# Residual input of the final layer norm: carried through the tensor engine's accumulation and evacuated by the scalar engine, in `shares_and_finish`

A Trainium2 kernel in raw Bass, reviewed for correctness before it was run.

## The reference

~~~python
import numpy as np
import jax
import jax.numpy as jnp
def _softmax(x, axis=-1):
    return jax.nn.softmax(x, axis=axis)
def _gelu(x):
    return jax.nn.gelu(x, approximate=True)
def _silu(x):
    return jax.nn.silu(x)
def _sigmoid(x):
    return jax.nn.sigmoid(x)
def _layernorm(x, axis=-1, eps=1e-05):
    m = jnp.mean(x, axis=axis, keepdims=True)
    v = jnp.var(x, axis=axis, keepdims=True)
    return (x - m) / jnp.sqrt(v + eps)
def _scatter_add(tgt, idx, src, axis=0):
    return tgt.at[idx].add(src)
def _segment_sum(src, seg, n):
    return jax.ops.segment_sum(src, seg, n)
kernel_name = 'mk_gnn_resnorm_d2_gnn_r64_321876'
def setup_inputs(seed: int=0):
    np.random.seed(seed)
    _w = jnp.asarray
    def _rec_inputs():
        import jax
        import jax.numpy as jnp
        _gk = jax.random.key(seed)
        x = -0.000202 + 1 * jax.random.normal(jax.random.fold_in(_gk, 1), (50000, 128), jnp.float32)
        src = jax.random.randint(jax.random.fold_in(_gk, 2), (25000,), 0, 50000, jnp.int32)
        dst = jnp.minimum((50000 * jax.random.uniform(jax.random.fold_in(_gk, 3), (25000,)) ** 2.0).astype(jnp.int32), 49999)
        _o = jnp.argsort(dst, stable=True)
        src = src[_o]
        dst = dst[_o]
        edge_attr_32 = 0.000196303 + 1.00016 * jax.random.normal(jax.random.fold_in(_gk, 11), (25000, 32), jnp.float32)
        return (x, src, dst, edge_attr_32)
    x, src, dst, edge_attr_32 = _rec_inputs()
    def _L0_gnn_setup():
        import jax, jax.numpy as jnp
        import numpy as np
        N_NODES = 50000
        N_EDGES = 12500
        NINP = 128
        D2 = 2 * NINP
        EPS = 1e-12
        def _l2norm(x):
            n = jnp.sqrt(jnp.sum(x * x, axis=-1, keepdims=True))
            return x / jnp.maximum(n, EPS)
        def _gcn_conv(x, W, b, src, dst, dinv):
            h = x @ W
            norm = dinv[src] * dinv[dst]
            agg = jax.ops.segment_sum(h[src] * norm[:, None], dst, num_segments=x.shape[0])
            agg = agg + (dinv * dinv)[:, None] * h
            return agg + b
        key = jax.random.key(seed)
        ks = jax.random.split(key, 11)
        s1 = 1.0 / np.sqrt(NINP)
        s2 = 1.0 / np.sqrt(D2)
        return {'node_embedding': jax.random.normal(ks[0], (N_NODES, NINP), jnp.float32), 'edge_index': jax.random.randint(ks[1], (2, N_EDGES), 0, N_NODES, dtype=jnp.int64), 'W1': jax.random.normal(ks[2], (NINP, D2), jnp.float32) * s1, 'b1': jnp.zeros((D2,), jnp.float32), 'Wf1': jax.random.normal(ks[3], (D2, D2), jnp.float32) * s2, 'bf1': jnp.zeros((D2,), jnp.float32), 'Wf2': jax.random.normal(ks[4], (D2, D2), jnp.float32) * s2, 'bf2': jnp.zeros((D2,), jnp.float32), 'W2': jax.random.normal(ks[5], (D2, NINP), jnp.float32) * s2, 'b2': jnp.zeros((NINP,), jnp.float32)}
    _L0_gnn_all = _L0_gnn_setup()
    _L0_gnn_in = {k: v for k, v in _L0_gnn_all.items() if k in ('W1', 'b1', 'Wf1', 'bf1', 'Wf2', 'bf2', 'W2', 'b2')}
    del _L0_gnn_all
    def _L1_gnn_setup():
        import jax, jax.numpy as jnp
        import numpy as np
        N, E = (50000, 12500)
        D_IN, HID, H, C, E_DIM = (128, 128, 4, 32, 32)
        key = jax.random.key(seed)
        ks = jax.random.split(key, 16)
        def lin(k, fan_in, fan_out):
            return jax.random.normal(k, (fan_in, fan_out), jnp.float32) / np.sqrt(fan_in)
        return {'x': jax.random.normal(ks[0], (N, D_IN), jnp.float32), 'edge_index': jax.random.randint(ks[1], (2, E), 0, N, jnp.int32), 'edge_attr': jax.random.normal(ks[2], (E, E_DIM), jnp.float32), 'Wq': lin(ks[3], D_IN, HID), 'bq': jnp.zeros((HID,), jnp.float32), 'Wk': lin(ks[4], D_IN, HID), 'bk': jnp.zeros((HID,), jnp.float32), 'Wv': lin(ks[5], D_IN, HID), 'bv': jnp.zeros((HID,), jnp.float32), 'We': lin(ks[6], E_DIM, HID), 'Wskip': lin(ks[7], D_IN, HID), 'bskip': jnp.zeros((HID,), jnp.float32), 'W1': lin(ks[8], HID, HID), 'b1': jnp.zeros((HID,), jnp.float32), 'W2': lin(ks[9], HID, HID), 'b2': jnp.zeros((HID,), jnp.float32)}
    _L1_gnn_all = _L1_gnn_setup()
    _L1_gnn_in = {k: v for k, v in _L1_gnn_all.items() if k in ('Wq', 'bq', 'Wk', 'bk', 'Wv', 'bv', 'We', 'Wskip', 'bskip', 'W1', 'b1', 'W2', 'b2')}
    del _L1_gnn_all
    return {'x': x, 'src': src, 'dst': dst, 'edge_attr_32': edge_attr_32, 'L0_gnn_W1': _L0_gnn_in['W1'], 'L0_gnn_b1': _L0_gnn_in['b1'], 'L0_gnn_Wf1': _L0_gnn_in['Wf1'], 'L0_gnn_bf1': _L0_gnn_in['bf1'], 'L0_gnn_Wf2': _L0_gnn_in['Wf2'], 'L0_gnn_bf2': _L0_gnn_in['bf2'], 'L0_gnn_W2': _L0_gnn_in['W2'], 'L0_gnn_b2': _L0_gnn_in['b2'], 'L1_gnn_Wq': _L1_gnn_in['Wq'], 'L1_gnn_bq': _L1_gnn_in['bq'], 'L1_gnn_Wk': _L1_gnn_in['Wk'], 'L1_gnn_bk': _L1_gnn_in['bk'], 'L1_gnn_Wv': _L1_gnn_in['Wv'], 'L1_gnn_bv': _L1_gnn_in['bv'], 'L1_gnn_We': _L1_gnn_in['We'], 'L1_gnn_Wskip': _L1_gnn_in['Wskip'], 'L1_gnn_bskip': _L1_gnn_in['bskip'], 'L1_gnn_W1': _L1_gnn_in['W1'], 'L1_gnn_b1': _L1_gnn_in['b1'], 'L1_gnn_W2': _L1_gnn_in['W2'], 'L1_gnn_b2': _L1_gnn_in['b2']}
def reference(x, src, dst, edge_attr_32, L0_gnn_W1, L0_gnn_b1, L0_gnn_Wf1, L0_gnn_bf1, L0_gnn_Wf2, L0_gnn_bf2, L0_gnn_W2, L0_gnn_b2, L1_gnn_Wq, L1_gnn_bq, L1_gnn_Wk, L1_gnn_bk, L1_gnn_Wv, L1_gnn_bv, L1_gnn_We, L1_gnn_Wskip, L1_gnn_bskip, L1_gnn_W1, L1_gnn_b1, L1_gnn_W2, L1_gnn_b2):
    import jax
    import jax.numpy as jnp
    def _L0_gnn_ref(node_embedding, edge_index, W1, b1, Wf1, bf1, Wf2, bf2, W2, b2):
        import jax, jax.numpy as jnp
        import numpy as np
        N_NODES = 50000
        N_EDGES = 12500
        NINP = 128
        D2 = 2 * NINP
        EPS = 1e-12
        def _l2norm(x):
            n = jnp.sqrt(jnp.sum(x * x, axis=-1, keepdims=True))
            return x / jnp.maximum(n, EPS)
        def _gcn_conv(x, W, b, src, dst, dinv):
            h = x @ W
            norm = dinv[src] * dinv[dst]
            agg = jax.ops.segment_sum(h[src] * norm[:, None], dst, num_segments=x.shape[0])
            agg = agg + (dinv * dinv)[:, None] * h
            return agg + b
        src, dst = (edge_index[0], edge_index[1])
        n = node_embedding.shape[0]
        deg = jax.ops.segment_sum(jnp.ones(src.shape[0], node_embedding.dtype), dst, num_segments=n) + 1.0
        dinv = jax.lax.rsqrt(deg)
        x = _gcn_conv(node_embedding, W1, b1, src, dst, dinv)
        x = _l2norm(x)
        def f(z):
            z1 = _gcn_conv(z, Wf1, bf1, src, dst, dinv)
            z1 = _l2norm(z1)
            return _gcn_conv(z1, Wf2, bf2, src, dst, dinv) + z
        k1 = f(x)
        k2 = f(x + 0.5 * k1)
        k3 = f(x + 0.5 * k2)
        k4 = f(x + k3)
        x = x + (k1 + 2.0 * k2 + 2.0 * k3 + k4) / 6.0
        return _gcn_conv(x, W2, b2, src, dst, dinv)
    def _L1_gnn_ref(x, edge_index, edge_attr, Wq, bq, Wk, bk, Wv, bv, We, Wskip, bskip, W1, b1, W2, b2):
        import jax, jax.numpy as jnp
        import numpy as np
        N, E = (50000, 12500)
        D_IN, HID, H, C, E_DIM = (128, 128, 4, 32, 32)
        src, dst = (edge_index[0], edge_index[1])
        n = x.shape[0]
        q = (x @ Wq + bq).reshape(n, H, C)
        k = (x @ Wk + bk).reshape(n, H, C)
        v = (x @ Wv + bv).reshape(n, H, C)
        e = (edge_attr @ We).reshape(-1, H, C)
        kj = k[src] + e
        vj = v[src] + e
        alpha = jnp.einsum('ehc,ehc->eh', q[dst], kj) / np.sqrt(C)
        amax = jax.ops.segment_max(alpha, dst, num_segments=n)
        amax = jnp.where(jnp.isfinite(amax), amax, 0.0)
        ex = jnp.exp(alpha - amax[dst])
        denom = jax.ops.segment_sum(ex, dst, num_segments=n)
        alpha = ex / (denom[dst] + 1e-16)
        agg = jax.ops.segment_sum(vj * alpha[:, :, None], dst, num_segments=n)
        out = agg.reshape(n, HID) + (x @ Wskip + bskip)
        h = jax.nn.gelu(out @ W1 + b1, approximate=True)
        h = jax.nn.gelu(h @ W2 + b2, approximate=True)
        return out + h
    edge_index = jnp.stack([src, dst])
    x = _layernorm(x + _L0_gnn_ref(x, edge_index, L0_gnn_W1, L0_gnn_b1, L0_gnn_Wf1, L0_gnn_bf1, L0_gnn_Wf2, L0_gnn_bf2, L0_gnn_W2, L0_gnn_b2), axis=-1)
    x = _layernorm(x + _L1_gnn_ref(x, edge_index, edge_attr_32, L1_gnn_Wq, L1_gnn_bq, L1_gnn_Wk, L1_gnn_bk, L1_gnn_Wv, L1_gnn_bv, L1_gnn_We, L1_gnn_Wskip, L1_gnn_bskip, L1_gnn_W1, L1_gnn_b1, L1_gnn_W2, L1_gnn_b2), axis=-1)
    return x
_drawn_inputs = setup_inputs
def setup_inputs(seed=0):
    import zlib
    import numpy as np
    out = dict(_drawn_inputs(seed))
    spreads = {'L0_gnn_b1': (0.0, 0.364),
     'L0_gnn_bf1': (0.0, 0.1),
     'L0_gnn_bf2': (0.0, 0.1),
     'L0_gnn_b2': (0.0, 0.1),
     'L1_gnn_bq': (0.0, 0.731),
     'L1_gnn_bk': (0.0, 0.8),
     'L1_gnn_bv': (0.0, 0.1),
     'L1_gnn_bskip': (0.0, 0.1),
     'L1_gnn_b1': (0.0, 0.308),
     'L1_gnn_b2': (0.0, 0.1)}
    factors = {}
    for name, (base, spread) in spreads.items():
        noise = np.random.default_rng([zlib.crc32(name.encode()), seed]).standard_normal(out[name].shape)
        drawn = base * np.exp(spread * noise) if base else spread * noise
        out[name] = jnp.asarray(drawn.astype(out[name].dtype))
    for name, factor in factors.items():
        out[name] = (out[name] * factor).astype(out[name].dtype)
    return out
~~~

## The kernel before

This version passed the check below.

Parts that the change does not touch are left out, as marked.

~~~python
import concourse.bass as bass
from concourse import mybir
F32 = mybir.dt.float32
F32R = mybir.dt.float32r
F16 = mybir.dt.float16
I32 = mybir.dt.int32
ALU = mybir.AluOpType
ACT = mybir.ActivationFunctionType
AX = mybir.AxisListType
P = 128
NODES, EDGES = 50000, 25000
D, H2 = 128, 256
HEADS, HC, ED = 4, 32, 32
TE = -(-EDGES // P)
TL = -(-(-(-NODES // P) - TE) // 8) * 8
TN = TE + TL
SLOTS, NPAD = TE * P, TN * P
QUARTER = TN // 4
LATE = 2 * QUARTER
OWN_ISSUED = 9
L2_EPS, LN_EPS, DEN_EPS = 1e-12, 1e-5, 1e-16
NEG = -3.0e38
RK = (0.5, 0.5, 1.0)
# ... lines 24 to 52 left out
class Counts:
    def __init__(self):
        self.total = {}
    def phase(self, count, rates, ring=4):
        return Phase(self, count, rates, ring)
class Phase:
# ... lines 59 to 69 left out
    def at(self, name, j, n=None):
        rate = self.rate[name]
        return j * rate + (self.base.get(name, 0) + (rate if n is None else n))
    def ring_at(self, name, j, s, back=0):
        rate = self.rate[name + "*"]
        return (j - s) * (rate // self.ring) + (self.base.get(name + str(s), 0) + rate * (1 - back))
# ... lines 76 to 81 left out
ALPHA, BETA, GAMMA = 16.25 / 6, 10.25 / 6, 4 / 6
Y_OF = (0.75, 1.75, 2.75)
C_OF = (0.25, 0.75, 1.75)
SQUARE = (4.0, 2.0, 1.0, 4.0)
BIAS_AT = {"b1": (0, 640), "bf1": (640, 896), "half": (896, 1152), "c0": (1152, 1408), "c1": (1408, 1664),
           "c2": (1664, 1920), "g": (1920, 2048), "b2": (2048, 2176)}
BIASES = 2176
# ... lines 89 to 105 left out
def gnn_kernel(nc, a, out):
    tensors = {}
    def sb(name, shape, dt=F32):
        return nc.alloc_sbuf_tensor(name, list(shape), dt)
    def dram(name, shape, dt=F32):
        return nc.dram_tensor(name, list(shape), dt, kind="Internal").ap()
    class Sems(dict):
        def __missing__(self, name):
            self[name] = nc.alloc_semaphore(name)
            return self[name]
    S = Sems()
# ... lines 117 to 143 left out
    psum = [nc.alloc_psum_tensor(f"bank{i}", [P, 512], F32) for i in range(8)]
    from contextlib import ExitStack
    m = dict(locals(), **tensors)
    with ExitStack() as kept:
        with ExitStack() as weighing:
            def held(name, shape, dt=F32):
                m[name] = weighing.enter_context(nc.sbuf_tensor(name, list(shape), dt, side="right"))
# ... lines 151 to 155 left out
            with ExitStack() as passing:
                def early(name, shape, dt=F32):
                    m[name] = passing.enter_context(nc.sbuf_tensor(name, list(shape), dt))
# ... lines 159 to 165 left out
            m["sums_all"] = kept.enter_context(nc.sbuf_tensor("sums_all", [P, TE, P], F32))
# ... lines 167 to 169 left out
def prepare(nc, a, S, counts, m):
# ... lines 171 to 173 left out
    def sb(name, shape, dt=F32):
        return ctx.enter_context(nc.sbuf_tensor(name, list(shape), dt))
    with ctx:
        src_i, dst_i, dst_f, own_three = (m[n] for n in ("src_i", "dst_i", "dst_f", "own_three"))
        Q = QUARTER
# ... lines 179 to 233 left out
        NV = m["links"] = [0]
        with nc.Block() as block:
            @block.sync
            def _(sp):
# ... lines 238 to 241 left out
                for i, row in enumerate((P - 1, 0)):
                    sp.dma_start(m["last_dst"][0:TE // 2, i:i + 1],
                                 a["dst"][row:row + 1, :].rearrange("o (j i) -> i j o", i=2)[i],
                                 allow_slow_non_contiguous=True).then_inc(S["last_out"], 16)
            @block.gpsimd
            def _(pool):
# ... lines 248 to 250 left out
                nc.gpsimd.iota(cols[:], [[1, TN]], base=0, channel_multiplier=0,
                               allow_small_or_imprecise_dtypes=True).then_inc(S["masks"], 1)
                nc.gpsimd.iota(pair_of[:].rearrange("p (j i) -> p j i", i=2), [[1, TE // 2], [0, 2]], base=0,
                               channel_multiplier=0, allow_small_or_imprecise_dtypes=True)
                nc.gpsimd.iota(row_of[:].rearrange("p (j i) -> p j i", i=2), [[0, TE // 2], [1, 2]], base=0,
                               channel_multiplier=2, allow_small_or_imprecise_dtypes=True)
                nc.gpsimd.iota(part[:], [[0, 1]], base=0, channel_multiplier=1,
                               allow_small_or_imprecise_dtypes=True).then_inc(S["masks"], 1)
                nc.gpsimd.memset(zeros[:], 0.0).then_inc(S["masks"], 1)
                pool.wait_ge(S["filled"], 3)
# ... lines 261 to 331 left out
        with nc.Block() as block:
# ... lines 333 to 445 left out
            def _(pe):
# ... lines 447 to 458 left out
                for t in range(TN):
# ... lines 460 to 462 left out
                    nc.tensor.matmul(psum[t // Q][:, at:at + 4], hot_row[:, t // 4 % 2, t % 4, :], picks[:, t, :],
                                     start=True, stop=True).then_inc(S["counted"], 1)
                pe.wait_ge(S["keys_linked"], 9)
                for k in range(4):
# ... lines 467 to 640 left out
def local_pass(nc, a, S, counts, m):
    from contextlib import ExitStack
    ctx = ExitStack()
    def sb(name, shape, dt=F32):
        return ctx.enter_context(nc.sbuf_tensor(name, list(shape), dt))
    pairs = TL // 2
    LAST = 13
# ... lines 648 to 651 left out
    FOUND = 7
    KINDS = 6
# ... lines 654 to 663 left out
    with ctx:
# ... lines 665 to 710 left out
        with nc.Block() as block:
# ... lines 712 to 736 left out
            def _(sp):
                load_weights(sp)
                def load_rows(n):
# ... lines 740 to 743 left out
                    sp.dma_start(rows_i[:, n % 2, :], a["dst_rows"][n * 2 * P:(n + 1) * 2 * P].partition_broadcast(P)
                                 ).then_inc(S[f"others_in{n % 2}"], 16)
                def store(turn, off, sem, table, tile, ring):
                    j = turn - off
# ... lines 748 to 858 left out
            def _(act):
                copy_weights(act)
                squared = [0]
                def copy(c, turn, off, bank):
                    j = turn - off
                    if not 0 <= j < pairs:
# ... lines 865 to 948 left out
            def _(dve):
# ... lines 950 to 973 left out
                def build(n):
                    if not 0 <= n < builds:
                        return
                    dve.wait_ge(S[f"others_in{n % 2}"], 16 * (n // 2 + 1))
                    for i in range(2):
                        last = v.tensor_scalar(built[:, n % 3, i, :], rows_i[:, n % 2, i * P:(i + 1) * P],
# ... lines 980 to 1107 left out
def coupled_stages(nc, a, S, counts, m):
    from contextlib import ExitStack
    ctx = ExitStack()
    def sb(name, shape, dt=F32):
        t = ctx.enter_context(nc.sbuf_tensor(name, list(shape), dt))
# ... lines 1113 to 1192 left out
def first_stage(nc, a, S, counts, m):
# ... lines 1194 to 1197 left out
    W = D + 1
    st = Steps(counts, {"carried": 2 * pairs, "summed": 2 * pairs, "scaled": pairs, "own_scaled": pairs,
# ... lines 1200 to 1202 left out
               {"gathered": (32, 4, pairs), "own_in": (16, 4, pairs), "sums_in": (16, 4, pairs),
                "degs_in": (16, 4, pairs), "stored": (32, 8, pairs)})
    def xt(j):
        return m["c_z1"][:].rearrange("p s (h c) -> p (s h) c", h=2)[:, j % 8, :]
    def g0(j):
        return m["c_z2"][:].rearrange("p s (h c) -> p (s h) c", h=2)[:, j % 8, :]
    with nc.Block() as block:
        @block.sync
        def _(sp):
            def load(j):
                if j >= 4:
                    sp.wait_ge(S["u_set"], st.at("u_set", j - 3))
                sp.dma_start(sums[:, 2 * j:2 * j + 2, :],
                             m["sum_tab"][2 * j:2 * j + 2, :, :].rearrange("t p f -> p t f")
                             ).then_inc(S[st.sem("sums_in", j)], 16)
                sp.dma_start(flat(own, j % 4, D), pair_rows(m["xo_tab"], j)).then_inc(S[st.sem("own_in", j)], 16)
            def load_degs(j):
                if j >= 4:
# ... lines 1221 to 1225 left out
            def store(j):
                sp.wait_ge(S["taken"], st.at("taken", j + 1))
                sp.dma_start(pair_rows(m["y_tab"][0], j), flat(y, j % 8, H2)).then_inc(S[st.sem("stored", j)], 16)
                sp.wait_ge(S["g_taken"], st.at("g_taken", j + 1))
                sp.dma_start(pair_rows(m["g0_tab"], j), g0(j).unsqueeze(1)).then_inc(S[st.sem("stored", j)], 16)
            for j in range(4):
                load(j)
# ... lines 1233 to 1259 left out
        def _(pe):
            def add_up(j, i):
# ... lines 1262 to 1266 left out
                nc.tensor.matmul(psum[j % 2][:, i * H2:i * H2 + W], sums[:, 2 * j + i, :],
                                 two(rows, j % 4, H2)[:, i, 0:W], start=True, stop=True).then_inc(S["summed"], 1)
            def turn_over(j):
                pe.wait_ge(S["u_set"], st.at("u_set", j + 1))
# ... lines 1271 to 1309 left out
        def _(act):
            def scale_own(j):
# ... lines 1312 to 1317 left out
                last.then_inc(S["own_scaled"], 1)
            def copy(j):
                act.wait_ge(S["turned"], st.at("turned", j + 1))
                if j >= 8:
                    act.wait_ge(S["second"], st.at("second", 2 * j - 14))
                nc.scalar.activation(xt(j), psum[2 + j % 2][:, 0:2 * P], ACT.Copy).then_inc(S["copied"], 1)
            def square(j):
                act.wait_ge(S["product"], st.at("product", j + 1))
# ... lines 1326 to 1432 left out
def norm_stage(nc, S, counts, m, r):
# ... lines 1434 to 1455 left out
    READY = 7
    with nc.Block() as block:
        @block.sync
        def _(sp):
            def load(j):
                if j >= 4:
                    sp.wait_ge(S["u_set"], st.at("u_set", j - 3))
                sp.dma_start(flat(own, j % 4, w), pair_rows(source, j)).then_inc(S[st.sem("own_in", j)], 16)
            def load_degs(j):
                if j >= 4:
# ... lines 1466 to 1468 left out
            def load_others(j):
# ... lines 1470 to 1472 left out
                for n, table in enumerate(others):
                    sp.dma_start(flat(zs[n], j % 4, w), pair_rows(table, j)).then_inc(S[st.sem("others_in", j)], 16)
            if r == 0:
                spread_out(sp, S, m, m["kap_tab"], 1)
# ... lines 1477 to 1515 left out
        def _(act):
# ... lines 1517 to 1539 left out
            def store(j):
                act.wait_ge(S["done"], st.at("done", j + 1))
                act.dma_start(pair_rows(target, j), flat(y, j % 8, w)).then_inc(S[st.sem("stored", j)], 16)
                if r == 1:
                    act.wait_ge(S["rest_set"], st.at("rest_set", j + 1))
# ... lines 1545 to 1560 left out
        def _(dve):
# ... lines 1562 to 1594 left out
            def add_t(j):
# ... lines 1596 to 1599 left out
                else:
                    dve.wait_ge(S[st.sem("others_in", j)], st.landed("others_in", j))
                    prev = two(zs[0], j % 4, H2)
                for i in range(2):
# ... lines 1604 to 1606 left out
            def begin_rest(j):
                dve.wait_ge(S[st.sem("others_in", j)], st.landed("others_in", j))
                if j >= 2:
                    dve.wait_ge(S["done"], st.at("done", j - 1))
# ... lines 1611 to 1618 left out
            def add_x(j):
                dve.wait_ge(S["u_set"], st.at("u_set", j + 1))
                dve.wait_ge(S[st.sem("others_in", j)], st.landed("others_in", j))
                for i in range(2):
                    part = two(y, j % 8, D)[:, i, :]
# ... lines 1624 to 1667 left out
def mix_stage(nc, S, counts, m, r):
# ... lines 1669 to 1683 left out
    with nc.Block() as block:
        @block.sync
        def _(sp):
            def load(j):
                if j >= 4:
                    sp.wait_ge(S["u_set"], st.at("u_set", j - 3))
                sp.dma_start(flat(own, j % 4, H2), pair_rows(source, j)).then_inc(S[st.sem("own_in", j)], 16)
            def load_others(j):
                if j >= 4:
# ... lines 1693 to 1695 left out
                if j >= 4:
                    sp.wait_ge(S["rest_set"], st.at("rest_set", j - 3))
                sp.dma_start(flat(z, j % 4, w), pair_rows(other, j)).then_inc(S[st.sem("others_in", j)], 16)
            for turn in range(pairs + 3):
                if turn < pairs:
# ... lines 1701 to 1708 left out
        def _(pe):
            def add_up(j, i):
# ... lines 1711 to 1713 left out
                nc.tensor.matmul(psum[j % 2][:, i * H2:(i + 1) * H2], sums[:, 2 * j + i, :],
                                 two(rows, j % 4, H2)[:, i, :], start=True, stop=True).then_inc(S["summed"], 1)
            def turn_over(j):
                pe.wait_ge(S["u_set"], st.at("u_set", j + 1))
# ... lines 1718 to 1747 left out
        def _(act):
            def copy(j):
                act.wait_ge(S["turned"], st.at("turned", j + 1))
                if j >= 2:
                    act.wait_ge(S["product"], st.at("product", j - 1))
                nc.scalar.activation(xt[:, j % 2, :], psum[2 + j % 2][:], ACT.Copy).then_inc(S["copied"], 1)
            def begin_rest(j):
                act.wait_ge(S[st.sem("others_in", j)], st.landed("others_in", j))
                if j >= 2:
                    act.wait_ge(S["taken"], st.at("taken", j - 1))
                nc.scalar.activation(rest[:, j % 2, 0:2 * w], z[:, j % 4, 0:2 * w], ACT.Copy, scale=factor
                                     ).then_inc(S["rest_set"], 1)
            def store(j):
                act.wait_ge(S["taken"], st.at("taken", j + 1))
                act.dma_start(pair_rows(target, j), flat(y, j % 8, w)).then_inc(S[st.sem("stored", j)], 16)
            for turn in range(pairs + 5):
                if 0 <= turn - 2 < pairs:
# ... lines 1765 to 1806 left out
def attention(nc, a, S, counts, m):
    from contextlib import ExitStack
    ctx = ExitStack()
    def sb(name, shape, dt=F32):
        t = ctx.enter_context(nc.sbuf_tensor(name, list(shape), dt))
# ... lines 1812 to 1825 left out
def scores(nc, a, S, counts, m):
    from contextlib import ExitStack
    ctx = ExitStack()
    def sb(name, shape, dt=F32):
        return ctx.enter_context(nc.sbuf_tensor(name, list(shape), dt))
# ... lines 1831 to 1837 left out
    with ctx:
# ... lines 1839 to 1841 left out
        GROUP = 14
        last_all = sb("a_last_all", [P, 2, GROUP, D])
        told = sb("a_told", [P, TE])
        K = 3 * ED + 2
# ... lines 1846 to 1862 left out
        with nc.Block() as block:
            @block.sync
            def _(sp):
# ... lines 1866 to 1887 left out
                load_last(0)
                def load(j, s):
                    if past(j, 4):
                        sp.wait_ge(S["edge_low"], ph.at("edge_low", j - 4))
                        sp.wait_ge(S["turned"], ph.at("turned", j - 4))
                    g, k = divmod(j, GROUP)
                    if k == 4 and g + 1 < pairs // GROUP:
                        load_last(g + 1)
                    sp.dma_start(run(ends[:, s, :, :]), pair_rows(m["x1_tab"], j)).then_inc(S[f"own_in{s}"], 16)
                    for part in range(3):
                        sp.dma_start(edge[part * ED:(part + 1) * ED, s, :],
                                     a["edge_attr"][0:ED, bass.ds(j * (2 * P), 2 * P)]).then_inc(S[f"own_in{s}"], 16)
                def store(j, s):
                    sp.wait_ge(S["values"], ph.at("values", j))
                    sp.dma_start(pair_rows(m["v_tab"], j), run(values[:, s, :, :])).then_inc(S[f"stored{s}"], 16)
                skewed(sp, pairs, [(0, load), (5, store)], unrolled=True)
                for s in range(4):
# ... lines 1905 to 1907 left out
            def _(pool):
                nc.gpsimd.memset(m["neg_half"][:], -0.5).then_inc(S["a_constants"], 1)
                def gather(j, s):
                    if past(j, 4):
                        pool_wait(pool, S["turned"], ph.at("turned", j - 4), S["apart"])
                        pool_wait(pool, S[f"gathered{s}"], ph.ring_at("gathered", j, s, back=1), S["apart"])
                    for i in range(2):
                        t = j * 2 + i
# ... lines 1916 to 1927 left out
            def _(pe):
                pe.wait_ge(S["a_split"], 5)
                def turn(j, s):
                    pe.wait_ge(S[f"gathered{s}"], ph.ring_at("gathered", j, s))
                    if past(j, 2):
                        pe.wait_ge(S["low"], ph.at("low", j - 2))
# ... lines 1934 to 1959 left out
            def _(act):
                def copy(j, s):
                    act.wait_ge(S["turned"], ph.at("turned", j))
                    if past(j, 2):
                        act.wait_ge(S["product"], ph.at("product", j - 2))
                    nc.scalar.activation(x_hi[:, s % 2, :], psum[s % 2][:], ACT.Copy).then_inc(S["copied"], 1)
                def edge_high(j, s):
                    act.wait_ge(S[f"own_in{s}"], ph.ring_at("own_in", j, s))
                    for i in range(2):
                        nc.scalar.activation(ends[:, s, i, :], ends[:, s, i, :], ACT.Copy,
# ... lines 1970 to 1973 left out
                def take(j, s):
                    act.wait_ge(S["product"], ph.at("product", j))
                    if past(j, 4):
                        act.wait_ge(S[f"stored{s}"], ph.ring_at("stored", j, s, back=1))
                    for i in range(2):
                        last = nc.scalar.activation(values[:, s, i, :], psum[2 + 2 * (s % 2) + i][:, D:2 * D], ACT.Copy)
# ... lines 1980 to 1992 left out
            def _(dve):
# ... lines 1994 to 2046 left out
                skewed(dve, pairs, [(0, edge_low), (1, low), (2, weigh), (4, keep)], unrolled=True)
def in_turns(total, steps):
    for t in range(total):
        for start, which, body in steps:
# ... lines 2051 to 2058 left out
def shares_and_finish(nc, a, S, counts, m):
    from contextlib import ExitStack
    ctx = ExitStack()
    def sb(name, shape, dt=F32):
        return ctx.enter_context(nc.sbuf_tensor(name, list(shape), dt))
    far, pairs, half = TL // 2, TE // 2, TE // 2
    BEGIN, BEHIND = 18, 10
    finish = far + pairs
    order, turn_of = [], []
    for t in range(BEGIN + BEHIND + 2 * pairs):
        coupled = t - BEGIN - BEHIND
        if coupled >= 0 and coupled % 2 == 0:
            order.append(coupled // 2)
        elif t - max(0, (coupled + 1) // 2) < far:
            order.append(TE // 2 + t - max(0, (coupled + 1) // 2))
        else:
            continue
        turn_of.append(t)
    assert sorted(order) == list(range(finish))
    total = turn_of[-1] + 10
    wide = D + HEADS
    w = SLOTS // 32
    v, psum, ident = nc.vector, m["psum"], m["ident"]
    fp = counts.phase(finish, {"far_in*": 16, "others_in*": 16, "turned": 1,
                            "copied": 1, "skip": 1, "skip_set": 1, "up": 1, "up_set": 1, "down": 1,
                            "down_set": 1, "back": 1, "shifted": 1, "y": 1, "stats": 2, "var": 1,
                            "inverse": 1, "done": 1, "scattered*": 32})
    ph = counts.phase(pairs, {"own_in*": 16, "weighed": 1, "carried": 2, "summed": 2,
                              "den": 3, "shared": 1})
    def each(t):
        return turn_of.index(t) if t in turn_of else None
    def every(t):
        return t // 2 if t % 2 == 0 and t < 2 * pairs else None
    def by_tile(line, odd):
        return line.rearrange("h (j o p) -> j o h p", o=2, p=P)[:, odd, :, :]
    with ctx:
        ids_i = sb("r_ids_i", [P, 3, w], I32)
        ids = sb("r_ids", [P, 3, w])
        starts = sb("r_starts", [P, w])
        ends = sb("r_ends", [P, w])
        al = sb("r_al", [P, w])
        up_to = sb("r_up_to", [P, w])
        run_max = sb("run_max", [P, w])
        pair = sb("r_pair", [P, 2])
        row = sb("r_row", [2, P])
        row0 = sb("r_row0", [1, 3, P + 1])
        side = sb("r_side", [P, 2])
        lines = sb("r_lines", [half, 2, HEADS, P])
        max_in = sb("r_max_in", [half, 2, HEADS, P])
        max_odd = sb("r_max_odd", [half, HEADS, P])
        v_in = sb("w_v", [P, 4, 2, D])
        rows = sb("w_rows", [P, 4, 2, wide])
        den = sb("w_dn", [P, 4, 2, HEADS])
        agg = sb("w_agg", [P, 4, 2, D])
        x_in = sb("fl_x", [P, 4, 2, D])
        x_again = sb("fl_x2", [P, 4, 2, D])
        xt = sb("fl_xt", [P, 2, 2 * P])
        skip = sb("fl_skip", [P, 4, 2 * P])
        up = sb("fl_up", [P, 2, 2 * P])
        down = sb("fl_down", [P, 2, 2 * P])
        shifts = sb("fl_shift", [P, 4, 2])
        y = sb("fl_y", [P, 4, 2, D])
        stats = sb("fl_stats", [P, 4, 2, 6])
        mv = sb("fl_mv", [P, 4, 2, 2])
        var = sb("fl_var", [P, 4, 2])
        inverse = sb("fl_inv", [P, 4, 2])
        with nc.Block() as block:
            @block.sync
            def _(sp):
                def ids_load(_):
                    for h in range(HEADS):
                        for n in range(3):
# ... lines 2131 to 2149 left out
                def max_load(_):
                    sp.wait_ge(S["r_moved"], 128)
                    for odd in range(2):
                        sp.dma_start(max_in[:, odd, :, :], by_tile(m["max_line"], odd)).then_inc(S["r_moved"], 16)
                def load(j):
                    s = j % 4
                    if j >= 4:
                        sp.wait_ge(S["summed"], ph.at("summed", j - 4))
                    sp.dma_start(run(v_in[:, s, :, :]), pair_rows(m["v_tab"], j)
                                 ).then_inc(S[f"own_in{s}"], 16)
                def far_load(j):
                    s = j % 4
                    if j >= 4:
                        sp.wait_ge(S["turned"], fp.at("turned", j - 4))
                    sp.dma_start(run(x_in[:, s, :, :]), pair_rows(m["x1_tab"], order[j])).then_inc(S[f"far_in{s}"], 16)
                def far_again(j):
                    s = j % 4
                    if j >= 4:
                        sp.wait_ge(S["y"], fp.at("y", j - 4))
                    sp.dma_start(run(x_again[:, s, :, :]), pair_rows(m["x1_tab"], order[j])
                                 ).then_inc(S[f"others_in{s}"], 16)
                in_turns(total, [(0, each, far_load), (0, 1, ids_load), (2, 1, line_store), (3, 1, line_load),
                                 (7, 1, row_move(0)), (11, 1, row_move(1)), (14, 1, max_store), (15, 1, max_load),
                                 (BEGIN - 4, every, load), (5, each, far_again)])
            @block.gpsimd
            def _(pool):
                def invert(j):
                    if j % 2 == 0:
                        return
                    s = j % 4
                    pool.wait_ge(S["var"], fp.at("var", j))
                    nc.gpsimd.tensor_tensor(inverse[:, s - 1:s + 1, :], var[:, s - 1:s + 1, :], m["neg_half"][:], ALU.pow
                                            ).then_inc(S["inverse"], 2)
                def scatter_both(j):
                    if j % 2:
                        scatter(j - 1)
                        scatter(j)
                def scatter(j):
                    pool.wait_ge(S["done"], fp.at("done", j))
                    for i in range(2):
                        t = 2 * order[j] + i
                        pool.indirect_dma_start(
                            out=m["out"], in_=y[:, j % 4, i, :], in_offset=None,
                            out_offset=bass.IndirectOffsetOnAxis(ap=m["node_of"][:, t:t + 1], axis=0),
                            bounds_check=NODES - 1, oob_is_err=False).then_inc(S[f"scattered{j % 4}"], 16)
                in_turns(total, [(7, each, scatter_both), (6, each, invert)])
                for s in range(4):
                    pool.wait_ge(S[f"scattered{s}"], fp.ring_end("scattered", s))
            @block.tensor
            def _(pe):
# ... lines 2200 to 2224 left out
                def add_up(i):
                    def step(j):
# ... lines 2227 to 2231 left out
                        nc.tensor.matmul(psum[s % 2][:, i * wide:(i + 1) * wide], m["sums_all"][:, j * 2 + i, :],
                                         rows[:, s, i, :], start=True, stop=True).then_inc(S["summed"], 1)
                    return step
                def turn(j):
                    s = j % 4
                    pe.wait_ge(S[f"far_in{s}"], fp.ring_at("far_in", j, s))
                    if j >= 1:
                        pe.wait_ge(S["copied"], fp.at("copied", j - 1))
                    for i in range(2):
                        last = nc.tensor.transpose(psum[2][:, i * P:(i + 1) * P], x_in[:, s, i, :],
                                                   ident[:])
                    last.then_inc(S["turned"], 1)
                def skip_(j):
                    pe.wait_ge(S["copied"], fp.at("copied", j))
                    if j >= 1:
                        pe.wait_ge(S["skip_set"], fp.at("skip_set", j - 1))
                    c = order[j]
                    last = nc.tensor.matmul(psum[3][:, 0:2 * P], m["w_skip"][:], xt[:, j % 2, :],
                                            start=True, stop=c >= pairs)
                    if c < pairs:
                        pe.wait_ge(S["shared"], ph.at("shared", c))
                        for i in range(2):
                            last = nc.tensor.matmul(psum[3][:, i * P:(i + 1) * P], agg[:, c % 4, i, :], ident[:],
                                                    start=False, stop=(i == 1))
                    last.then_inc(S["skip"], 1)
                def up_(j):
                    pe.wait_ge(S["skip_set"], fp.at("skip_set", j))
                    if j >= 1:
                        pe.wait_ge(S["up_set"], fp.at("up_set", j - 1))
                    nc.tensor.matmul(psum[4][:, 0:2 * P], m["w_up"][:], skip[:, j % 4, :], start=True, stop=True
                                     ).then_inc(S["up"], 1)
                def down_(j):
                    pe.wait_ge(S["up_set"], fp.at("up_set", j))
                    if j >= 1:
                        pe.wait_ge(S["down_set"], fp.at("down_set", j - 1))
                    nc.tensor.matmul(psum[5][:, 0:2 * P], m["w_down"][:], up[:, j % 2, :], start=True, stop=True
                                     ).then_inc(S["down"], 1)
                def back(j):
                    pe.wait_ge(S["down_set"], fp.at("down_set", j))
                    if j >= 2:
                        pe.wait_ge(S["y"], fp.at("y", j - 2))
                    for i in range(2):
                        out_ = psum[6 + j % 2][:, i * P:(i + 1) * P]
                        nc.tensor.matmul(out_, skip[:, j % 4, i * P:(i + 1) * P], ident[:], start=True, stop=False)
                        last = nc.tensor.matmul(out_, down[:, j % 2, i * P:(i + 1) * P], ident[:], start=False, stop=True)
                    last.then_inc(S["back"], 1)
                in_turns(total, [(0, 1, alpha_turn), (BEGIN + 2, every, add_up(0)), (0, each, turn), (1, each, skip_),
                                 (6, 1, pair_turn(0)), (9, 1, side_turn(0)), (10, 1, pair_turn(1)),
                                 (13, 1, side_turn(1)), (17, 1, max_turn),
                                 (BEGIN + 3, every, add_up(1)), (2, each, up_), (3, each, down_), (5, each, back)])
            @block.scalar
            def _(act):
                def line_copy(_):
                    act.wait_ge(S["r_turned"], 1)
                    nc.scalar.activation(lines[:, 0, :, :].rearrange("j h p -> j (h p)"), psum[0][0:half, 0:HEADS * P],
                                         ACT.Copy).then_inc(S["r_lined"], 1)
                def weight(_):
                    act.wait_ge(S["r_ready"], 10)
                    flat = m["alpha"][:].rearrange("p t h -> p (t h)")
                    nc.scalar.activation(flat, flat, ACT.Exp).then_inc(S["r_exp"], 1)
                def copy(j):
                    act.wait_ge(S["turned"], fp.at("turned", j))
                    if j >= 2:
                        act.wait_ge(S["skip"], fp.at("skip", j - 2))
                    nc.scalar.activation(xt[:, j % 2, :], psum[2][:, 0:2 * P], ACT.Copy
                                         ).then_inc(S["copied"], 1)
                def skip_(j):
                    act.wait_ge(S["skip"], fp.at("skip", j))
                    if j >= 4:
                        act.wait_ge(S["back"], fp.at("back", j - 4))
                    nc.scalar.activation(skip[:, j % 4, :], psum[3][:, 0:2 * P], ACT.Identity,
                                         bias=m["b_skip"][:]).then_inc(S["skip_set"], 1)
                def up_(j):
                    act.wait_ge(S["up"], fp.at("up", j))
                    if j >= 2:
                        act.wait_ge(S["down"], fp.at("down", j - 2))
                    nc.scalar.activation(up[:, j % 2, :], psum[4][:, 0:2 * P], ACT.Gelu_apprx_tanh,
                                         bias=m["b_up"][:]).then_inc(S["up_set"], 1)
                def down_(j):
                    act.wait_ge(S["down"], fp.at("down", j))
                    if j >= 2:
                        act.wait_ge(S["back"], fp.at("back", j - 2))
                    nc.scalar.activation(down[:, j % 2, :], psum[5][:, 0:2 * P], ACT.Gelu_apprx_tanh,
                                         bias=m["b_down"][:]).then_inc(S["down_set"], 1)
                def apply_both(j):
                    if j % 2:
                        apply(j - 1)
                        apply(j)
                def apply(j):
                    s = j % 4
                    act.wait_ge(S["shifted"], fp.at("shifted", j))
                    for i in range(2):
                        last = nc.scalar.activation(y[:, s, i, :], y[:, s, i, :], ACT.Identity,
                                                    bias=shifts[:, s, i:i + 1], scale=inverse[:, s, i:i + 1])
                    last.then_inc(S["done"], 1)
                in_turns(total, [(0, each, copy), (1, 1, line_copy), (1, each, skip_), (2, each, up_), (3, each, down_),
                                 (7, each, apply_both), (18, 1, weight)])
            @block.vector
            def _(dve):
                n = [0]
                def link(ins):
                    n[0] += 1
                    ins.then_inc(S["r_linked"], 1)
                    dve.wait_ge(S["r_linked"], n[0])
                def line_copy(_):
                    dve.wait_ge(S["r_turned"], 1)
                    v.tensor_copy(lines[:, 1, :, :], psum[1][0:half, 0:HEADS * P].rearrange(
                        "j (h p) -> j h p", p=P)[:, :, ::-1]).then_inc(S["r_lined"], 1)
                def gates(_):
                    dve.wait_ge(S["r_ids"], 16 * 12)
                    link(v.tensor_copy(ids[:], ids_i[:]))
# ... lines 2343 to 2401 left out
                def weigh(j):
                    s = j % 4
                    if j == 0:
                        dve.wait_ge(S["r_exp"], 1)
                    dve.wait_ge(S[f"own_in{s}"], ph.ring_at("own_in", j, s))
                    if j >= 4:
                        dve.wait_ge(S["summed"], ph.at("summed", j - 4))
# ... lines 2409 to 2432 left out
                def divide(j):
                    s = j % 4
                    dve.wait_ge(S["summed"], ph.at("summed", j))
                    if j >= 4:
                        dve.wait_ge(S["skip"], fp.at("skip", order.index(j - 4)))
                    bank = psum[s % 2][:, 0:2 * wide].rearrange("p (i n) -> p i n", i=2)
                    v.tensor_scalar(den[:, s, :, :], bank[:, :, D:wide], DEN_EPS, None, ALU.add).then_inc(S["den"], 1)
                    dve.wait_ge(S["den"], ph.at("den", j, 1))
                    v.reciprocal(den[:, s, :, :], den[:, s, :, :]).then_inc(S["den"], 1)
                    dve.wait_ge(S["den"], ph.at("den", j, 2))
                    v.tensor_tensor(den[:, s, :, :], den[:, s, :, :],
                                    m["lead"][:, j * 2:j * 2 + 2].unsqueeze(2).to_broadcast([P, 2, HEADS]),
                                    ALU.mult).then_inc(S["den"], 1)
                    dve.wait_ge(S["den"], ph.at("den", j, 3))
                    for i in range(2):
                        last = v.tensor_tensor(agg[:, s, i, :].rearrange("p (h c) -> p h c", c=HC),
                                               bank[:, i, 0:D].rearrange("p (h c) -> p h c", c=HC),
                                               den[:, s, i, :].unsqueeze(2).to_broadcast([P, HEADS, HC]), ALU.mult)
                    last.then_inc(S["shared"], 1)
                def norm(j):
                    s = j % 4
                    dve.wait_ge(S["back"], fp.at("back", j))
                    dve.wait_ge(S[f"others_in{s}"], fp.ring_at("others_in", j, s))
                    if j >= 4:
                        dve.wait_ge(S[f"scattered{s}"], fp.ring_at("scattered", j, s, back=1))
                    v.tensor_tensor(y[:, s, :, :].rearrange("p i c -> p (i c)"), psum[6 + s % 2][:, 0:2 * P],
                                    x_again[:, s, :, :].rearrange("p i c -> p (i c)"), ALU.add).then_inc(S["y"], 1)
                    dve.wait_ge(S["y"], fp.at("y", j))
                    for i in range(2):
                        last = v.bn_stats(stats[:, s, i, :], y[:, s, i, :])
                    last.then_inc(S["stats"], 1)
                    dve.wait_ge(S["stats"], fp.at("stats", j, 1))
                    for i in range(2):
                        last = v.bn_aggr(mv[:, s, i, :], stats[:, s, i, :])
                    last.then_inc(S["stats"], 1)
                    dve.wait_ge(S["stats"], fp.at("stats", j))
                    v.tensor_scalar(var[:, s, :], mv[:, s, :, 1], LN_EPS, None, ALU.add).then_inc(S["var"], 1)
                def shift_both(j):
                    if j % 2:
                        dve.wait_ge(S["inverse"], fp.at("inverse", j))
                        s = (j - 1) % 4
                        v.scalar_tensor_tensor(shifts[:, s:s + 2, :], mv[:, s:s + 2, :, 0], -1.0,
# ... lines 2475 to 2481 left out
def kernel(**inputs):
# ... lines 2483 to 2506 left out
    a = {n[3:]: nc.dram_tensor(n, v.shape, mybir.dt.from_np(v.dtype), kind="ExternalInput").ap()
         for n, v in arrays.items()}
    out = nc.dram_tensor("out_dram", [NODES, D], F32, kind="ExternalOutput").ap()
# ... lines 2510 to 2513 left out
~~~

## The change

The last stage loaded every pair of `x1_tab` tiles twice: once to transpose for the skip product, and once more to add the residual on the vector engine. This version drops the second load and adds the residual inside the accumulation of `back`, as a third identity matmul over the transposed copy `xt`. That copy now lives in a ring of eight so it survives until `back`. The PSUM result is moved to `y` by a scalar-engine copy named `settle`, which takes one full-width PSUM addition off the vector engine and one load stream off the DMA queues.

~~~diff
--- before.py
+++ after.py
@@ -2078,9 +2078,9 @@
     total = turn_of[-1] + 10
     wide = D + HEADS
     w = SLOTS // 32
     v, psum, ident = nc.vector, m["psum"], m["ident"]
-    fp = counts.phase(finish, {"far_in*": 16, "others_in*": 16, "turned": 1,
+    fp = counts.phase(finish, {"far_in*": 16, "turned": 1,
                             "copied": 1, "skip": 1, "skip_set": 1, "up": 1, "up_set": 1, "down": 1,
                             "down_set": 1, "back": 1, "shifted": 1, "y": 1, "stats": 2, "var": 1,
                             "inverse": 1, "done": 1, "scattered*": 32})
     ph = counts.phase(pairs, {"own_in*": 16, "weighed": 1, "carried": 2, "summed": 2,
@@ -2110,10 +2110,9 @@
         rows = sb("w_rows", [P, 4, 2, wide])
         den = sb("w_dn", [P, 4, 2, HEADS])
         agg = sb("w_agg", [P, 4, 2, D])
         x_in = sb("fl_x", [P, 4, 2, D])
-        x_again = sb("fl_x2", [P, 4, 2, D])
-        xt = sb("fl_xt", [P, 2, 2 * P])
+        xt = sb("fl_xt", [P, 8, 2 * P])
         skip = sb("fl_skip", [P, 4, 2 * P])
         up = sb("fl_up", [P, 2, 2 * P])
         down = sb("fl_down", [P, 2, 2 * P])
         shifts = sb("fl_shift", [P, 4, 2])
@@ -2161,17 +2160,11 @@
                     s = j % 4
                     if j >= 4:
                         sp.wait_ge(S["turned"], fp.at("turned", j - 4))
                     sp.dma_start(run(x_in[:, s, :, :]), pair_rows(m["x1_tab"], order[j])).then_inc(S[f"far_in{s}"], 16)
-                def far_again(j):
-                    s = j % 4
-                    if j >= 4:
-                        sp.wait_ge(S["y"], fp.at("y", j - 4))
-                    sp.dma_start(run(x_again[:, s, :, :]), pair_rows(m["x1_tab"], order[j])
-                                 ).then_inc(S[f"others_in{s}"], 16)
                 in_turns(total, [(0, each, far_load), (0, 1, ids_load), (2, 1, line_store), (3, 1, line_load),
                                  (7, 1, row_move(0)), (11, 1, row_move(1)), (14, 1, max_store), (15, 1, max_load),
-                                 (BEGIN - 4, every, load), (5, each, far_again)])
+                                 (BEGIN - 4, every, load)])
             @block.gpsimd
             def _(pool):
                 def invert(j):
                     if j % 2 == 0:
@@ -2245,9 +2238,9 @@
                     pe.wait_ge(S["copied"], fp.at("copied", j))
                     if j >= 1:
                         pe.wait_ge(S["skip_set"], fp.at("skip_set", j - 1))
                     c = order[j]
-                    last = nc.tensor.matmul(psum[3][:, 0:2 * P], m["w_skip"][:], xt[:, j % 2, :],
+                    last = nc.tensor.matmul(psum[3][:, 0:2 * P], m["w_skip"][:], xt[:, j % 8, :],
                                             start=True, stop=c >= pairs)
                     if c < pairs:
                         pe.wait_ge(S["shared"], ph.at("shared", c))
                         for i in range(2):
@@ -2272,9 +2265,10 @@
                         pe.wait_ge(S["y"], fp.at("y", j - 2))
                     for i in range(2):
                         out_ = psum[6 + j % 2][:, i * P:(i + 1) * P]
                         nc.tensor.matmul(out_, skip[:, j % 4, i * P:(i + 1) * P], ident[:], start=True, stop=False)
-                        last = nc.tensor.matmul(out_, down[:, j % 2, i * P:(i + 1) * P], ident[:], start=False, stop=True)
+                        last = nc.tensor.matmul(out_, down[:, j % 2, i * P:(i + 1) * P], ident[:], start=False, stop=False)
+                        last = nc.tensor.matmul(out_, xt[:, j % 8, i * P:(i + 1) * P], ident[:], start=False, stop=True)
                     last.then_inc(S["back"], 1)
                 in_turns(total, [(0, 1, alpha_turn), (BEGIN + 2, every, add_up(0)), (0, each, turn), (1, each, skip_),
                                  (6, 1, pair_turn(0)), (9, 1, side_turn(0)), (10, 1, pair_turn(1)),
                                  (13, 1, side_turn(1)), (17, 1, max_turn),
@@ -2290,11 +2284,11 @@
                     flat = m["alpha"][:].rearrange("p t h -> p (t h)")
                     nc.scalar.activation(flat, flat, ACT.Exp).then_inc(S["r_exp"], 1)
                 def copy(j):
                     act.wait_ge(S["turned"], fp.at("turned", j))
-                    if j >= 2:
-                        act.wait_ge(S["skip"], fp.at("skip", j - 2))
-                    nc.scalar.activation(xt[:, j % 2, :], psum[2][:, 0:2 * P], ACT.Copy
+                    if j >= 8:
+                        act.wait_ge(S["back"], fp.at("back", j - 8))
+                    nc.scalar.activation(xt[:, j % 8, :], psum[2][:, 0:2 * P], ACT.Copy
                                          ).then_inc(S["copied"], 1)
                 def skip_(j):
                     act.wait_ge(S["skip"], fp.at("skip", j))
                     if j >= 4:
@@ -2312,8 +2306,15 @@
                     if j >= 2:
                         act.wait_ge(S["back"], fp.at("back", j - 2))
                     nc.scalar.activation(down[:, j % 2, :], psum[5][:, 0:2 * P], ACT.Gelu_apprx_tanh,
                                          bias=m["b_down"][:]).then_inc(S["down_set"], 1)
+                def settle(j):
+                    s = j % 4
+                    act.wait_ge(S["back"], fp.at("back", j))
+                    if j >= 4:
+                        act.wait_ge(S[f"scattered{s}"], fp.ring_at("scattered", j, s, back=1))
+                    nc.scalar.activation(y[:, s, :, :].rearrange("p i c -> p (i c)"), psum[6 + s % 2][:, 0:2 * P], ACT.Copy
+                                         ).then_inc(S["y"], 1)
                 def apply_both(j):
                     if j % 2:
                         apply(j - 1)
                         apply(j)
@@ -2323,9 +2324,9 @@
                     for i in range(2):
                         last = nc.scalar.activation(y[:, s, i, :], y[:, s, i, :], ACT.Identity,
                                                     bias=shifts[:, s, i:i + 1], scale=inverse[:, s, i:i + 1])
                     last.then_inc(S["done"], 1)
-                in_turns(total, [(0, each, copy), (1, 1, line_copy), (1, each, skip_), (2, each, up_), (3, each, down_),
+                in_turns(total, [(6, each, settle), (0, each, copy), (1, 1, line_copy), (1, each, skip_), (2, each, up_), (3, each, down_),
                                  (7, each, apply_both), (18, 1, weight)])
             @block.vector
             def _(dve):
                 n = [0]
@@ -2450,14 +2451,8 @@
                                                den[:, s, i, :].unsqueeze(2).to_broadcast([P, HEADS, HC]), ALU.mult)
                     last.then_inc(S["shared"], 1)
                 def norm(j):
                     s = j % 4
-                    dve.wait_ge(S["back"], fp.at("back", j))
-                    dve.wait_ge(S[f"others_in{s}"], fp.ring_at("others_in", j, s))
-                    if j >= 4:
-                        dve.wait_ge(S[f"scattered{s}"], fp.ring_at("scattered", j, s, back=1))
-                    v.tensor_tensor(y[:, s, :, :].rearrange("p i c -> p (i c)"), psum[6 + s % 2][:, 0:2 * P],
-                                    x_again[:, s, :, :].rearrange("p i c -> p (i c)"), ALU.add).then_inc(S["y"], 1)
                     dve.wait_ge(S["y"], fp.at("y", j))
                     for i in range(2):
                         last = v.bn_stats(stats[:, s, i, :], y[:, s, i, :])
                     last.then_inc(S["stats"], 1)
~~~

## The check

The check is the build for the chip, then a run in the instruction-level simulator with its race detector on. The run must end, and the outputs must be finite and agree with the reference within bounds. The ways it can end:

A. it passes
B. a data race: two accesses to the same memory (SBUF, PSUM or DRAM) that nothing orders, a PSUM bank conflict among them
C. a semaphore race: a wait that different increments can meet, or an increment or clear that is not ordered with a wait and can change what the wait sees
D. deadlock or hang: instructions wait on each other for ever, whether the build finds the cycle, the simulator stops, or the run times out
E. NaN or inf turns up in an output or on the way
F. wrong values: finite, but they differ from the reference by more than the check allows
G. a read of memory that was never written or still holds another tile's data, or an access out of bounds
H. the build refuses the kernel: no space, an operand or instruction that the hardware rules do not allow, or a check of the builder such as low-precision accumulation
I. the chip stops the program with an error

## The review, before the run

**`xt` ring.** ACT `copy(j)` writes `xt[:, j % 8, :]`; PE reads it in `skip_(j)` and again in `back(j)`. PE has already waited for `copied(j)` in `skip_`, so the later read is covered by program order. Reuse is guarded by `act.wait_ge(S["back"], fp.at("back", j - 8))`, the last read of that slot. The old `skip` wait is no longer needed. `psum[2]` is still protected by `turned(j)` and by PE's wait for `copied(j-1)`. Safe.

**Banks 6 and 7.** `back(j)` writes `psum[6 + j % 2]` after waiting for `y(j-2)`, which `settle` now raises when its PSUM read completes. `s % 2` equals `j % 2`, so both sides name the same bank. The first half's group is closed before the second half's `start=True`; the PSUM page says that start clears the written bits of the whole bank. The added matmul uses `start=False`, and `stop=True` moved to it. Safe.

**`y` ring.** `settle(j)` overwrites slot `j % 4` after waiting for `scattered` with `back=1`. That value is base + (j−s)·8, so 32 for j=4: both scatters of j−4. The scatter followed `done(j-4)`, which followed `shifted` and the statistics, so every old reader has finished. `norm` waits for `y(j)` before `bn_stats`. Safe.

**Waits that left the vector engine.** The DVE no longer waits for `scattered`, and that wait also protected `shifts` and `inverse` against ACT's reads in `apply(j-4)`. The order survives: `settle(j)` comes after `apply(j-4)` and itself waits for `scattered`, and DVE waits for its `y`. Pool reaches `inverse` through `var(j)`. Safe.

**Counts.** `y` still rises by one per j over 198 trips, now from ACT only. `others_in*` leaves the rate table together with its only visible producer and consumer in this stage. No later stage is visible.

**Deadlock, by turns.**
- PE's pipeline steps in turn T need ACT results from turns up to T−1: `copied(j-1)`, `skip_set`, `up_set`, `down_set`, and `y(j-2)` at the latest at T−1.
- ACT's first step in T, `settle`, needs PE's `back` of T−1.
- `copy` needs `back(j-8)`, at the latest in T−3.
- For even j−4, the scatter comes with j−3, at turn_of[j−3]+7, no later than turn_of[j]+4; `settle` runs at +6.
- Gaps in `turn_of` (only even turns after 171) widen these margins.
- The run lasts until `turn_of[-1] + 10`, enough for every step.

The new edge is DVE `norm` waiting for ACT, hence for all of ACT's previous turn, including `apply_both` and, at turn 18, `weight`. That is sound if `norm` starts at 6, `shift_both` at 7, and the last `r_ready` comes by turn 18. The DVE schedule is left out. The visible starts fit this: `back` at 5, `invert` at 6, `apply_both` and `scatter_both` at 7.

**Values.** `xt[:, j % 8, i*P:(i+1)*P]` is [channel, node]. As stationary operand against the identity it gives [node, channel], exactly as for `skip` and `down`. The source is the same `order[j]` pair as before. All tiles of this sum are fp32, and an odd pad node can affect only its own row. The sum is skip + down + x, which the reference normalises.

**Space.** Removing `x_again` frees 4,096 bytes per partition; `xt` grows from 2,048 to 8,192. The net is +2,048. The stage's listed tiles come to about 84 KB, and `sums_all` takes 196·128·4 = 100,352. Against the roughly 208 KiB usable in the SBUF page, about 28 KB remain for the persistent tiles, some of which are not shown. It probably fits.

**Least trust:** the unseen DVE schedule around `norm`, then the 2 KiB of extra SBUF.

Chances: A 80, B 3, C 1, D 6, E 1, F 2, G 1, H 5, I 1.

Forecast: A.

## The result

The version passed the check. It also gave the right result on a Trainium2 chip.

## An earlier try

An earlier version of this change deadlocked:

~~~text
DeadlockException: Deadlock detected!
simulate(): machine quiescent with 15 timeline(s) still parked — deadlock:
  core 0 I-86453: parked on SemWait { wait: SyncWait { sync_type: semaphore, id: 203, ant_name: Some("summed"), wait_mode: sem_ge_imm, wait_value: Some(1962), wait_reg: None }, receive_overhead_ns: 0 }
  core 0 I-87104: parked on SemWait { wait: SyncWait { sync_type: semaphore, id: 183, ant_name: Some("var"), wait_mode: sem_ge_imm, wait_value: Some(116), wait_reg: None }, receive_overhead_ns: 8 }
  core 0 I-88995: parked on DeviceAcquire { device: Engine { engine: PE, component: WAIT_STAGE }, role: OTHER, parts: DeviceParts { mask: 65535, mode: 0 } }
  core 0 I-88995: parked on SemWait { wait: SyncWait { sync_type: semaphore, id: 206, ant_name: Some("carried"), wait_mode: sem_ge_imm, wait_value: Some(1962), wait_reg: None }, receive_overhead_ns: 29 }
  core 0 I-88997: parked on DeviceAcquire { device: Engine { engine: PE, component: WAIT_STAGE }, role: OTHER, parts: DeviceParts { mask: 65535, mode: 0 } }
[cut]
~~~

From that version to this one:

~~~diff
--- before.py
+++ after.py
@@ -2319,20 +2319,20 @@
                         apply(j - 1)
                         apply(j)
                 def apply(j):
                     s = j % 4
                     act.wait_ge(S["shifted"], fp.at("shifted", j))
                     for i in range(2):
                         last = nc.scalar.activation(y[:, s, i, :], y[:, s, i, :], ACT.Identity,
                                                     bias=shifts[:, s, i:i + 1], scale=inverse[:, s, i:i + 1])
                     last.then_inc(S["done"], 1)
-                in_turns(total, [(0, each, copy), (1, 1, line_copy), (1, each, skip_), (2, each, up_), (3, each, down_),
-                                 (7, each, apply_both), (6, each, settle), (18, 1, weight)])
+                in_turns(total, [(6, each, settle), (0, each, copy), (1, 1, line_copy), (1, each, skip_), (2, each, up_), (3, each, down_),
+                                 (7, each, apply_both), (18, 1, weight)])
             @block.vector
             def _(dve):
                 n = [0]
                 def link(ins):
                     n[0] += 1
                     ins.then_inc(S["r_linked"], 1)
                     dve.wait_ge(S["r_linked"], n[0])
                 def line_copy(_):
                     dve.wait_ge(S["r_turned"], 1)
~~~

## Which parts matter

Each of these was run through the same check:

- the change without its part at lines 2276 to 2296 (from `last = nc.tensor.matmul(out_, down[:, j % 2, i * P:(i + 1) * P], ident`) of the kernel before: read memory that it had not written, or went out of bounds ("RuntimeError: Attempt to read data for sbuf tensor fl_xt (id: 202) accessed memory that's potentially conflicting with /   - c_rest (line 1112, ")

## Why

**Where `settle` stands in the scalar engine's list.** This decides the outcome, and the earlier try shows it: the only printed difference is the position of `(6, each, settle)`.

In the earlier try, ACT's turn ran `copy`, `skip_`, `up_`, `down_`, `apply_both`, and then `settle`. `copy` waits for PE's `turn`, and `up_` waits for PE's `up_`. On PE, `turn` stands after `add_up(0)`, and `up_` stands after `add_up(1)`. The log shows PE parked on `carried`. The ACT and Pool blocks are printed without any `carried` increment, so by elimination its producer is most likely the vector engine, in lines left out.

On the vector engine, `norm` now waits for `y`, which only `settle` raises. If the carry stands behind `norm` there, the ring closes:
- ACT's `settle` stands behind steps that wait for PE.
- PE is held at its `carried` wait.
- The vector engine's carry stands behind `norm`, which waits for `settle`.

Pool's wait on `var` fits, because `norm` raises `var`.

With `settle` first, its waits are `back(j)` and the scatter of `j - 4`. `back` starts at 5 and `settle` at 6, so PE issued that `back` in the turn before, and nothing of ACT's current turn stands in front of it. `norm` can go on, and a carry that stands behind it can follow.

**The `xt` ring.** `copy` writes `xt[:, j % 8, :]`, and `skip_` and `back` read the same index. `act.wait_ge(S["back"], fp.at("back", j - 8))` guards reuse. ACT program order guards it too, since the `settle` steps already passed have waited for later `back`s.

The run with lines 2276 to 2296 left out confirms that the index changes belong together. `copy` then filled only slots `j % 2` while `skip_` read `j % 8`, and the simulator refused a read of `fl_xt` that still conflicted with `c_rest`.

A ring of four would have deadlocked (not run). On ACT, `copy(4)` in turn 4 would wait for `back(0)`. On PE, `back(0)` is in turn 5, behind `turn(5)`, which waits for `copied(4)`.

**The accumulation.** The three matmuls of one half close with `stop=True` before the other half's `start=True`. On a chip, a separate loop for the residual would have lost sums (not run): the PSUM page of the Trainium skill says a start clears the written bits of the whole bank, so the first half's late addend would overwrite its partial sum.

**Banks 6 and 7, and `y`.** PE's `back` waits `pe.wait_ge(S["y"], fp.at("y", j - 2))`, and `settle` raises `y` once its PSUM read is complete. `settle` also waits for `scattered` with `back=1` before it overwrites the slot. The wait moved from `norm` together with the write. Left behind on the vector engine, it would not have held the new writer directly (not run).

**Not settled.** The log is cut before any entry that names ACT or the vector engine, and the vector engine's list is left out. The ring above is therefore the reading that fits the printed lines and is not shown whole. A second ring, through `apply_both` waiting for `shifted` ahead of `settle`, depends on the same unseen order. PE parked on `carried` speaks for the first. No run tested the residual matmul alone or the `scattered` wait.

## On a chip

This version also gave the right result on a Trainium2 chip, so the simulator's pass was confirmed for that run. The PSUM page of the Trainium skill says that two engines in one bank and quadrant at once raise an error and can return wrong data. What keeps `settle` and `back` apart in banks 6 and 7 is the pair of semaphore waits in the code, whatever the timing.

## The review in hindsight

The forecast was right. The deciding step was "ACT's first step in T, `settle`, needs PE's `back` of T−1", together with naming "DVE `norm` waiting for ACT" as the new edge. The earlier try differs in exactly that position and deadlocks. The review also gave its least trust to the unseen vector-engine schedule around `norm`, which is where the rest of that ring most likely lies.

There is one real gap. The deadlock count lists what PE needs from ACT: "PE's pipeline steps in turn T need ACT results from turns up to T−1". PE also waits for the vector engine, as the printed `pe.wait_ge(S["shared"], ph.at("shared", c))` in `skip_` shows, and most likely for `carried` too, on which the earlier try's log shows PE parked. A ring through all three engines was therefore never walked. The review also did not say that `settle`'s place at the head of the list carries the safety. Trying it at the end of the printed ACT list would have shown ACT's waits on PE standing in front of the value `norm` needs.

## What to carry to other kernels

When a step moves from one engine to another, treat its place in the new engine's instruction list as part of the synchronisation. Walk the ring through every engine, including those that only pass a wait along. Put a step that releases another engine ahead of steps that wait for work depending on that release. When a buffer ring is deepened, change the writer's index, every reader's index and the reuse wait together; the run that left the writer's index at `j % 2` was refused on a read of `fl_xt`.
